# A change to a kernel

A Trainium2 kernel in raw Bass. Each change is traced through the code before it is run; then its result is given, and at the end why.

## The inputs

The reference program's inputs, by name, type and shape:

~~~text
x: float32 [2, 1024, 256]
ctx_1024: float32 [2, 154, 256]
mask_1x1xSxS2_bk1: bool [1, 1, 1024, 154]
L0_xattn_Wq: float32 [256, 1024]
L0_xattn_bq: float32 [1024]
L0_xattn_Wk: float32 [256, 1024]
L0_xattn_bk: float32 [1024]
L0_xattn_Wv: float32 [256, 1024]
L0_xattn_bv: float32 [1024]
L0_xattn_Wo: float32 [1024, 256]
L0_xattn_bo: float32 [256]
L0_ffn_norm_g: float32 [256]
L0_ffn_norm_b: float32 [256]
L0_ffn_slot_g: float32 [256]
L0_ffn_slot_b: float32 [256]
L0_ffn_scale: float32 [1]
L0_ffn_slot_embeds: float32 [16, 64, 256]
L0_ffn_Wg: float32 [16, 256, 512]
L0_ffn_bg: float32 [16, 512]
L0_ffn_Wu: float32 [16, 256, 512]
L0_ffn_bu: float32 [16, 512]
L0_ffn_Wd: float32 [16, 512, 256]
L0_ffn_bd: float32 [16, 256]
~~~

## The kernel

This version passes the check below. Parts that the changes do not touch are left out, as marked.

~~~python
from contextlib import ExitStack
import numpy as np
import concourse.bass as bass
from concourse import mybir
P = 128
F32 = mybir.dt.float32
F32R = mybir.dt.float32r
BF16 = mybir.dt.bfloat16
U8 = mybir.dt.uint8
ALU = mybir.AluOpType
ACT = mybir.ActivationFunctionType
AX = mybir.AxisListType.X
EPS = 1e-5
MASKED = -1e30
LATER_LOGITS_DVE = {'L': 1, 'A': 4}
LATER_SLOTS_ACT = {}
LATER_SLOTS_DVE = {}
LATER_SLOTS_POOL = {}
WARM = 16
LATER_LOGITS = {"E": 4}
SLOTS_HEAD = [("H", 0), ("H", 1), ("D", 0), ("MX", 1, 0), ("MB", 1, 0), ("MX", 1, 1)]
NS, NT, NA = 3, 2, 3
A_LATE = 5
STORE_LAG = 3
LATER_DVE = {"R": 3.5, "T": 0.5}
LATER_ACT = {"S": 2.5, "Q": 0.5}
STEP = "R1 LN S00 PV0 S01 T0 Q0 R0 PV1 Q1 S10 T1 T2 Y0 XN Y1 S11 xT0 xT1"
PASSES = ((0, 0), (1, 0), (0, 1))
def attention_schedule(groups, quads):
    steps = groups * quads
    order = []
    for n in range(steps + 2):
        g, q = divmod(n, quads)
        now, nxt, last, before = n < steps, n + 1 < steps, 1 <= n <= steps, n >= 2
        norm, result = q == 1 and g + 1 < groups, q == 1 and g >= 1
        parts = {"Q0": [("Q", n + 1, 0)] * nxt, "Q1": [("Q", n + 1, 1)] * nxt,
                 "S00": [("S", n, 0, 0)] * now, "S01": [("S", n, 0, 1)] * now,
                 "S10": [("S", n, 1, 0)] * now, "S11": [("S", n, 1, 1)] * now,
                 "R0": [("R", n, 0)] * now, "R1": [("R", n - 1, 1)] * last,
                 "T0": [("T", n - 1, 0)] * last, "T1": [("T", n - 1, 1)] * last, "T2": [("T", n - 1, 2)] * last,
                 "PV0": [("PV", n - 2, 0)] * before, "PV1": [("PV", n - 2, 1)] * before,
                 "LN": [("LN", g + 1)] * norm, "XN": [("XN", g + 1)] * norm,
                 "Y0": [("Y", g - 1, 0)] * result, "Y1": [("Y", g - 1, 1)] * result,
                 "xT0": [("xT", g + 1, 0)] * (q == quads - 2 and g + 1 < groups and now),
                 "xT1": [("xT", g + 1, 1)] * (q == quads - 2 and g + 1 < groups and now)}
        for part in STEP.split():
            order += parts[part]
    return order
def later(order, by):
    at = [i + by.get(ev[0], 0) for i, ev in enumerate(order)]
    return [order[i] for i in sorted(range(len(order)), key=lambda i: (at[i], i))]
def program(nc, io):
# ... lines 53 to 59 left out
    B, N, D = x.shape
    SK = ctx.shape[1]
    DM = Wq.shape[1]
    DH = 64
    E, SLOTS, _ = slot_embeds.shape
    F = Wg.shape[2]
    KD = D // P
    TILES = B * N // P
    TB = N // P
    GROUPS = TILES // 2
    PAIRS = DM // P
    QUADS = PAIRS // 2
    TAIL = SK - P
    PK = 2 * SK
    T4 = 4 * TAIL
    ES = E * SLOTS
    ST = ES // P
    FT = F // P
    DN = D + 2
    assert D == 2 * P and DM == 1024 and ES == 1024 and F == 512 and B == 2 and T4 <= P
    values = [[("V", b, c, 0), ("V", b, c, 1)] for b in range(B) for c in range(2)]
    prologue = [("cT", k) for k in range(KD)] + [("warm", WARM), ("split", 1), ("K", 0), ("K", 1), ("LN", 0), ("XN", 0)]
    prologue += [("K", p) for p in range(2, PAIRS)] + [("split", 2)] + values[0] + [("xT", 0, 0), ("xT", 0, 1)]
    prologue += values[1] + [("mask",), ("Q", 0, 0), ("Q", 0, 1)] + values[2] + values[3] + [("split", 3)]
    attention = attention_schedule(GROUPS, QUADS)
    last_q, last_y = attention.index(("Q", GROUPS * QUADS - 1, 1)), attention.index(("Y", GROUPS - 1, 0))
    tail = attention[last_q + 1:last_y]
    for t in range(ST):
        at = (t + 1) * len(tail) // ST
        tail.insert(min(at + t, len(tail)), ("seT", t))
    head = attention[:last_q + 1]
    norms = [("SA",)] + [("SB", t) for t in range(ST)]
    for k, ev in enumerate(norms):
        head.insert(head.index(("S", GROUPS // B * QUADS + 1 + k, 0, 0)), ev)
    attention = head + tail + [("N2", 0), ("N2", 1), ("N2", 2), ("x2T", 0)] + attention[last_y:]
    attention_dve = later(attention, LATER_DVE)
    attention_act = later(attention, LATER_ACT)
    logits = []
    for i in range(TILES):
        logits += [("x2T", i + 1)] * (i + 1 < TILES) + [("N2", i + 3)] * (i + 3 < TILES) + [("L", i)]
        logits += [("A", i)] * (i < TILES - A_LATE)
        logits += {TB: [("MX", 0, 0)], TB + 2: [("MB", 0, 0), ("MX", 0, 1)], TB + 4: [("MB", 0, 1)],
                   TB + 5: [("E", 0)], TB + 6: [("E", 1)], TB + 7: [("E", 2)]}.get(i, [])
    logits_act = later(logits, LATER_LOGITS)
# ... lines 104 to 115 left out
    for kind, e, *_ in experts:
        if e + 2 < E and kind == "GU":
            pieces += [(e + 2, 0), (e + 2, 1)]
        elif e + 2 < E and kind == "EO":
            pieces += [(e + 2, 2)]
    piece_no = {piece: i for i, piece in enumerate(pieces)}
# ... lines 122 to 125 left out
    acc_no, t_no, s_no, high_no = {}, {}, {}, {}
    for ev in prologue + attention + logits + slots + experts + combine:
        if ev[0] in ("cT", "K", "V", "xT", "Q", "PV", "Y", "seT", "x2T", "MX", "MB", "D", "sT", "HT", "EO", "CO"):
            acc_no[ev] = len(acc_no)
        if ev[0] == "T":
            t_no[ev] = len(t_no)
        if ev[0] == "S":
            s_no[ev] = len(s_no)
        if ev[0] in ("cT", "K", "xT", "Q", "PV", "seT", "x2T", "sT", "HT"):
            high_no[ev] = len(high_no)
    top = ExitStack()
    top.enter_context(nc.allow_non_contiguous_dma(reason="three bias vectors, one value a partition"))
    def sb(stack, name, shape, dt=F32):
        return stack.enter_context(nc.sbuf_tensor(name, shape, dt))
    def halves(stack, name, shape):
        return [sb(stack, name + "_high", shape, F32R), sb(stack, name + "_low", shape, F32R)]
    def sem(name):
        return top.enter_context(nc.semaphore(name))
# ... lines 144 to 158 left out
    att = ExitStack()
    kbd = sb(att, "kbd", [P, B, 2, PAIRS, PK], F32R)
    def small(name, half, at, shape, dt=F32):
        return nc.alloc_sbuf_tensor_at(name, shape, dt, offset=room + 4 * (half * PAIRS * PK + at))
# ... lines 163 to 181 left out
    xT = halves(att, "xT", [P, KD, 2 * P])
# ... lines 183 to 191 left out
    cT = halves(pro, "cT", [P, KD, B, SK])
# ... lines 193 to 217 left out
    at = (ST + 1) * D
# ... lines 219 to 230 left out
    RAW = 6
    w_raw = sb(ex, "w_raw", [P, RAW, 1024])
    BW = 2 * F + D
# ... lines 234 to 249 left out
    ps = top.enter_context(nc.psum_tensor("ps", [P, 8, 512], F32))
    def acc(no):
        return ps[:, NS + NT + no % NA, :]
# ... lines 253 to 261 left out
    const_pool, const_dve, mask_ready = sem("const_pool"), sem("const_dve"), sem("mask_ready")
    zeros_ready, bk_ready = sem("zeros_ready"), sem("bk_ready")
    acc_full, acc_high, acc_free = sem("acc_full"), sem("acc_high"), sem("acc_free")
    split_high, split_low, late_low = sem("split_high"), sem("split_low"), sem("late_low")
    v_ready, v_high, v_low = sem("v_ready"), sem("v_high"), sem("v_low")
    cT4_ready = sem("cT4_ready")
# ... lines 268 to 272 left out
    dve_step, pool_step = sem("dve_step"), sem("pool_step")
# ... lines 274 to 280 left out
        "w_high", "gate_low", "up_low", "down_low", "b_high", "b_low"))
    gu_full, gate_ready, hid_ready = sem("gu_full"), sem("gate_ready"), sem("hid_ready")
    c_ready, ct_full, ct_high, ct_low, out_ready = (sem(s) for s in (
        "c_ready", "ct_full", "ct_high", "ct_low", "out_ready"))
    ATT_END = acc_no[("Y", GROUPS - 1, 1)] + 1
    SLOTS_END = acc_no[("sT", B * ST - 1)] + 1
    EXPERTS_END = acc_no[("EO", E - 1)] + 1
    def wait_used(eng, ev):
        eng.wait_ge(acc_free, acc_no[ev] + 1)
    def wait_done(eng, ev):
        eng.wait_ge(acc_full, acc_no[ev] + 1)
    def weight_piece(e, w):
        return [(w_gu[s][:, e % 2, w] if w < 2 else w_d[s][:, e % 2]) for s in range(2)]
    def weight_half(i, c):
        sizes = [w[:, :, :] if i % 2 == 0 else w[:, :].rearrange("p (k n) -> p k n", k=KD) for w in (wkq, wvo)[i % 2]]
        sizes.append(wraw[:, i % 2].rearrange("p (k n) -> p k n", k=KD))
        return [w[:, :, c * 512:(c + 1) * 512] for w in sizes]
    def key_blocks(p, src):
        keys = src[:, 0:B * SK].rearrange("p (b s) -> p b s", b=B)
        return [(slice(0, DH), slice(0, SK), keys[0:DH]), (slice(DH, P), slice(SK, PK), keys[DH:P])]
    def prologue_over(eng):
        eng.wait_ge(split_low, 4)
        eng.wait_ge(late_low, 4)
        eng.wait_ge(v_low, 2 * B)
        eng.wait_ge(mask_ready, 1)
        wait_done(eng, values[-1][1])
    block = top.enter_context(nc.Block())
    @block.sync
    def _(sp):
        sp.dma_start(ctx_main[:], ctx[:, 0:P].rearrange("b p d -> p b d")).then_inc(d_ctx, 16)
        sp.dma_start(ctx_tail[:], ctx[:, P:SK].rearrange("b p d -> p b d")).then_inc(d_ctx, 16)
        weights = [w.rearrange("(k p) n -> p k n", p=P) for w in (Wk, Wv, Wq, Wo)]
        def load_weights(i):
            if i >= 2:
                sp.wait_ge(split_high, 2 * (i - 1))
                sp.wait_ge(split_low, 2 * (i - 1))
            k = weights[i].shape[1]
            if i == 0:
                for c in range(2):
                    sp.dma_start(weight_half(0, c)[2], weights[0][:, :, c * 512:(c + 1) * 512]).then_inc(d_w0[c], 16)
                return
            sp.dma_start(wraw[:, i % 2].rearrange("p (k n) -> p k n", k=k), weights[i]).then_inc(d_w[i], 16)
        load_weights(0)
        sp.dma_start(bk_c[:], bk.rearrange("(m p) -> p m", p=P)).then_inc(d_bk, 16)
        x_t = x.rearrange("b (t p) d -> p (b t) d", p=P)
        sp.dma_start(x1[:, 0:2], x_t[:, 0:2]).then_inc(d_x, 16)
        load_weights(1)
        load_weights(2)
        sp.dma_start(bq_c[:], bq.rearrange("(m p) -> p m", p=P)).then_inc(d_small, 16)
        sp.dma_start(bv_c[:], bv.rearrange("(m p) -> p m", p=P)).then_inc(d_small, 16)
        sp.dma_start(bo_b[:], bo.unsqueeze(0).to_broadcast([P, D])).then_inc(d_small, 16)
        sp.dma_start(mask_u8[:], mask.rearrange("a b (t p) k -> p (a b t) k", p=P)).then_inc(d_mask, 16)
        sp.dma_start(x1[:, 2:TILES], x_t[:, 2:TILES]).then_inc(d_x, 16)
        load_weights(3)
        sp.dma_start(gain[:], norm_g.unsqueeze(0).to_broadcast([P, D])).then_inc(d_gain, 16)
        sp.dma_start(shift[:], norm_b.unsqueeze(0).to_broadcast([P, D])).then_inc(d_gain, 16)
        sp.wait_ge(s_full, s_no[("S", GROUPS // B * QUADS - 1, 1, 1)] + 1)
# ... lines 338 to 349 left out
        for bias, at in ((bg, 0), (bu, F), (bd, 2 * F)):
# ... lines 351 to 370 left out
        for s in d_out:
            sp.wait_ge(s, 16 * TILES // 2)
    @block.gpsimd
    def _(pool):
        steps = [0]
        def link(ins):
            steps[0] += 1
            ins.then_inc(pool_step, 1)
            pool.wait_ge(pool_step, steps[0])
        link(pool.memset(ident[:], 0.0))
        link(pool.affine_select(out=ident[:], in_=ident[:], compare_op=ALU.not_equal, fill=1.0, base=0,
                                pattern=[[-1, P]], channel_multiplier=1))
        pool.tensor_copy(ident16[:], ident[:]).then_inc(const_pool, 1)
        link(pool.memset(quad_mask[:], 1.0))
        link(pool.affine_select(out=quad_mask[:], in_=quad_mask[:], compare_op=ALU.is_ge, fill=0.0, base=0,
                                pattern=[[-TAIL, 4], [0, DH]], channel_multiplier=1))
        pool.affine_select(out=quad_mask[:], in_=quad_mask[:], compare_op=ALU.is_ge, fill=0.0, base=TAIL - 1,
                           pattern=[[TAIL, 4], [0, DH]], channel_multiplier=-1).then_inc(const_pool, 1)
        for s in range(2):
            link(pool.memset(vm[s][:].rearrange("p b q (a d) -> p (b q) a d", a=3)[:, :, 1].bitcast(F32), 0.0))
        link(pool.memset(kbd[0:DH, :, :, :, SK:PK].rearrange("p b s q k -> p (b s q) k").bitcast(F32), 0.0))
        link(pool.memset(kbd[DH:P, :, :, :, 0:SK].rearrange("p b s q k -> p (b s q) k").bitcast(F32), 0.0))
        pool.engine_nop().then_inc(zeros_ready, 1)
        pool.wait_ge(const_dve, 1)
        def step(ev):
            if ev[0] == "split" and ev[1] >= 2:
                for c in range(2):
                    high, low, raw = weight_half(ev[1], c)
                    pool.wait_ge(split_high, 2 * ev[1] + c + 1)
                    pool.tensor_tensor(low, raw, high, ALU.subtract).then_inc(late_low, 1)
            elif ev[0] == "LN":
                g = ev[1]
                pool.wait_ge(var_ready, g + 1)
                link(pool.tensor_tensor(rstd[:, 0], bmv[:, :, 1], eps[:], ALU.add))
                pool.tensor_tensor(rstd[:, 1], rstd[:, 0], mhalf[:, 0:2], ALU.pow).then_inc(rstd_ready, 1)
            elif ev[0] == "XN":
                g = ev[1]
                if g == 0:
                    pool.wait_ge(d_small, 48)
                pool.wait_ge(xn_ready, g + 1)
                pool.tensor_tensor(x1[:, 2 * g:2 * g + 2], x1[:, 2 * g:2 * g + 2],
                                   bo_b[:].unsqueeze(1).to_broadcast([P, 2, D]), ALU.add).then_inc(xbo_ready, 1)
            elif ev[0] == "R":
                _, n, pp = ev
                pool.wait_ge(recip_ready, 2 * n + pp + 1)
                if n >= 2:
                    pool.wait_ge(t_full, 3 * (n - 2) + 3)
                heads = slice(2 * pp, 2 * pp + 2)
                pool.tensor_tensor(prob[:, n % 2, :, heads, :], expo[:, n % 2, pp, :, :, 0:P],
                                   prec[:, n % 2, pp].unsqueeze(3).to_broadcast([P, 2, 2, P]), ALU.mult)
                pool.tensor_tensor(prob_t[:, n % 2, :, heads, :], expo[:, n % 2, pp, :, :, P:SK],
                                   prec[:, n % 2, pp].unsqueeze(3).to_broadcast([P, 2, 2, TAIL]), ALU.mult)\
                    .then_inc(norm_ready, 1)
            elif ev[0] == "Y" and ev[2] == 1:
                g = ev[1]
                pool.wait_ge(mv2_ready, 2 * g + 2)
                v = mv2[:, 2 * g:2 * g + 2, 1]
                link(pool.tensor_tensor(norm2[:, 0], v, eps[:], ALU.add))
                link(pool.tensor_tensor(norm2[:, 1], norm2[:, 0], mhalf[:, 0:2], ALU.pow))
                link(pool.tensor_tensor(norm2[:, 2], v, norm2[:, 1], ALU.mult))
                link(pool.tensor_tensor(norm2[:, 3], norm2[:, 2], norm2[:, 1], ALU.mult))
                link(pool.tensor_tensor(norm2[:, 4], norm2[:, 3], eps[:], ALU.add))
                link(pool.tensor_tensor(norm2[:, 5], norm2[:, 4], mhalf[:, 0:2], ALU.pow))
                pool.tensor_tensor(rstd2[:, 2 * g:2 * g + 2], norm2[:, 5], norm2[:, 1], ALU.mult)\
                    .then_inc(rstd2_ready, 1)
            elif ev[0] == "SA":
                pool.wait_ge(se_var, 1)
                link(pool.tensor_tensor(srs[:, 0], smv[:, :, 1], eps[:, 0:1].to_broadcast([P, ST]), ALU.add))
                pool.tensor_tensor(srs[:, 1], srs[:, 0], mhalf[:], ALU.pow).then_inc(se_rstd, 1)
            elif ev[0] == "N2":
                i = ev[1]
                pool.wait_ge(x2_centered, i + 1)
                if i == 0:
                    pool.wait_ge(d_gain, 32)
                link(pool.tensor_tensor(x2f[:, i % 3], x2f[:, i % 3], gain[:], ALU.mult))
                pool.tensor_tensor(x2f[:, i % 3], x2f[:, i % 3], shift[:], ALU.add).then_inc(x2_ready, 1)
            elif ev[0] == "x2T":
                i = ev[1]
                pool.wait_ge(x2_high, i + 1)
                pool.tensor_tensor(x2[1][:, i, 0:D], x2f[:, i % 3], x2[0][:, i, 0:D], ALU.subtract).then_inc(x2_low, 1)
            elif ev[0] == "E":
                n = ev[1]
                b, t = divmod(n, ST)
                wait_used(pool, ("MB", b, 1))
                if n < 3:
                    wait_done(pool, ("MX", 0, 1))
                    wait_used(pool, ("seT", ST - 1))
                else:
                    pool.wait_ge(d_low, n - 2)
                pool.tensor_tensor(disp_f[n % 3][:], lsb[:, b * TB:(b + 1) * TB, t * P:(t + 1) * P],
                                   nb_b[:, b, t * P:(t + 1) * P].unsqueeze(1).to_broadcast([P, TB, P]), ALU.add)\
                    .then_inc(d_shift, 1)
        for ev in prologue + attention + logits + later(slots, LATER_SLOTS_POOL):
            step(ev)
        wait_used(pool, ("D", B * ST - 1))
        for e, w in pieces:
# ... lines 467 to 469 left out
            pool.wait_ge(w_high, i + 1)
            high, low = weight_piece(e, w)
            pool.tensor_tensor(low, w_raw[:, i % RAW].rearrange("p (k n) -> p k n", k=KD if w == 0 else FT), high,
                               ALU.subtract).then_inc(gate_low if w == 0 else down_low, 1)
    @block.scalar
    def _(act):
        def high_half(ev, dst, src, bias=0.0):
            wait_done(act, ev)
            act.activation(dst, src, ACT.Identity, bias=bias).then_inc(acc_high, 1)
        def split_weights(i):
            if i:
                act.wait_ge(d_w[i], 16)
            if i >= 2:
                wait_done(act, ("K", PAIRS - 1) if i == 2 else values[-1][1])
            for c in range(2):
                high, _, raw = weight_half(i, c)
                if i == 0:
                    act.wait_ge(d_w0[c], 16)
                act.activation(high, raw, ACT.Identity, scale=DH ** -0.5 if i == 0 else 1.0).then_inc(split_high, 1)
        def weights_high(e, w):
            i = piece_no[e, w]
            act.wait_ge(d_raw[i % RAW], 16 * (i // RAW + 1))
            if e >= 2:
                act.wait_ge(gu_full, e - 1) if w < 2 else wait_done(act, ("EO", e - 2))
            act.copy(weight_piece(e, w)[0],
                     w_raw[:, i % RAW].rearrange("p (k n) -> p k n", k=KD if w < 2 else FT)).then_inc(w_high, 1)
        split_weights(0)
        act.wait_ge(bk_ready, 1)
        def step(ev):
# ... lines 499 to 571 left out
            elif ev[0] == "H":
# ... lines 573 to 575 left out
                elif n == 0:
                    act.wait_ge(x2_low, TILES)
                else:
                    act.wait_ge(l_full, TILES)
                act.wait_ge(d_exp, n + 1)
# ... lines 581 to 597 left out
            elif ev[0] == "HT":
                e = ev[1]
                high_half(ev, hT[0][:, e % 2].rearrange("p f s -> p (f s)"), acc(no))
            elif ev[0] == "EO" and ev[1] + 2 < E:
                weights_high(ev[1] + 2, 2)
            elif ev[0] == "C":
# ... lines 604 to 607 left out
            elif ev[0] == "CT":
# ... lines 609 to 611 left out
                if k == 0:
                    for low in (gate_low, up_low, down_low):
                        act.wait_ge(low, E)
                    act.wait_ge(w_high, 3 * E)
                if i >= 2:
                    wait_done(act, ("CO", i - 2))
                act.copy(combT[0][:, i % 2, 4 * c:4 * c + 4].rearrange("p t n -> p (t n)"), ps[:, k % 4, :])\
                    .then_inc(ct_high, 1)
        for ev in prologue + attention_act + logits_act + later(slots, LATER_SLOTS_ACT):
            step(ev)
        wait_done(act, ("D", B * ST - 1))
# ... lines 623 to 628 left out
        for e, w in pieces[2:6]:
            weights_high(e, w)
        for ev in experts + combine:
            step(ev)
    @block.vector
    def _(dve):
        steps = [0]
        def link(ins):
            steps[0] += 1
            ins.then_inc(dve_step, 1)
            dve.wait_ge(dve_step, steps[0])
        def low_half(ev, dst, src, high, bias=None):
            dve.wait_ge(acc_high, high_no[ev] + 1)
            if bias is None:
                dve.tensor_tensor(dst, src, high, ALU.subtract).then_inc(acc_free, 1)
            else:
                dve.scalar_tensor_tensor(out=dst, in0=src, scalar=bias, in1=high, op0=ALU.add, op1=ALU.subtract)\
                    .then_inc(acc_free, 1)
        dve.memset(eps[:], EPS)
        dve.memset(mhalf[:], -0.5)
        dve.memset(ones[:], 1.0).then_inc(const_dve, 1)
        def split_weights(i):
            for c in range(2):
                high, low, raw = weight_half(i, c)
                dve.wait_ge(split_high, 2 * i + c + 1)
                if i == 0:
                    dve.scalar_tensor_tensor(out=low, in0=raw, scalar=DH ** -0.5, in1=high, op0=ALU.mult,
                                             op1=ALU.subtract).then_inc(split_low, 1)
                else:
                    dve.tensor_tensor(low, raw, high, ALU.subtract).then_inc(split_low, 1)
        def weights_low(e):
            i = piece_no[e, 1]
            high, low = weight_piece(e, 1)
            dve.wait_ge(w_high, i + 1)
            dve.tensor_tensor(low, w_raw[:, i % RAW].rearrange("p (k n) -> p k n", k=KD), high, ALU.subtract)\
                .then_inc(up_low, 1)
        dve.wait_ge(d_bk, 16)
        dve.tensor_scalar(bk_c[:], bk_c[:], DH ** -0.5, None, ALU.mult).then_inc(bk_ready, 1)
        split_weights(0)
        dve.wait_ge(bk_ready, 1)
        dve.wait_ge(const_pool, 2)
        def step(ev):
            no = acc_no.get(ev)
            if ev[0] == "cT":
                k = ev[1]
                low_half(ev, cT[1][:, k], acc(no)[:, 0:B * SK].rearrange("p (b s) -> p b s", b=B), cT[0][:, k])
                if k == KD - 1:
                    wait_used(dve, ev)
                    for s in range(2):
                        for kk in range(KD):
                            ins = dve.tensor_copy(cT4[s][:, kk],
                                                  cT[s][:, kk, :, P:SK].unsqueeze(2).to_broadcast([P, B, 4, TAIL]))
                    ins.then_inc(cT4_ready, 1)
            elif ev[0] == "split" and ev[1] < 2:
                split_weights(ev[1])
            elif ev[0] == "mask":
                dve.wait_ge(d_mask, 16)
                dve.tensor_scalar(maskb[:], mask_u8[:], MASKED, None, ALU.mult).then_inc(mask_ready, 1)
            elif ev[0] == "K":
                p = ev[1]
                dve.wait_ge(acc_high, high_no[ev] + 1)
                for at, cols, src in key_blocks(p, acc(no)):
                    ins = dve.scalar_tensor_tensor(out=kbd[at, :, 1, p, cols], in0=src, scalar=bk_c[at, p:p + 1],
                                                   in1=kbd[at, :, 0, p, cols], op0=ALU.add, op1=ALU.subtract)
                ins.then_inc(acc_free, 1)
            elif ev[0] == "V":
                _, b, c, t = ev
                m = 4 * b + 2 * c + t
                if t == 0:
                    src = acc(no).rearrange("p (q a d) -> p q a d", q=4, a=2)
                    view = [v[:, b, 4 * c:4 * c + 4, :].rearrange("p q (a d) -> p q a d", a=3)[:, :, 0:3:2] for v in vm]
                    dve.wait_ge(v_high, m + 1)
                    dve.tensor_tensor(view[1], src, view[0], ALU.subtract).then_inc(acc_free, 1)
                else:
                    wait_done(dve, ev)
                    if m >= 2:
                        dve.wait_ge(v_low, m // 2)
                    dve.tensor_tensor(v_f[:], acc(no)[0:T4, :].rearrange("p (q n) -> p q n", q=2),
                                      quad_mask[:].rearrange("p a d -> p (a d)").unsqueeze(1).to_broadcast([T4, 2, 4 * DH]),
                                      ALU.mult).then_inc(v_ready, 1)
                    dve.wait_ge(v_high, m + 1)
                    dve.tensor_tensor(vt[1][:, b, 2 * c:2 * c + 2, :], v_f[:], vt[0][:, b, 2 * c:2 * c + 2, :],
                                      ALU.subtract).then_inc(v_low, 1)
                    dve.wait_ge(v_low, m // 2 + 1)
                    dve.engine_nop().then_inc(acc_free, 1)
            elif ev[0] == "LN":
                g = ev[1]
                dve.wait_ge(d_x, 16 if g == 0 else 32)
                for j in range(2):
                    ins = dve.bn_stats(bst[:, j], x1[:, 2 * g + j])
                link(ins)
                for j in range(2):
                    ins = dve.bn_aggr(bmv[:, j], bst[:, j])
                ins.then_inc(var_ready, 1)
            elif ev[0] == "XN":
                g = ev[1]
                dve.wait_ge(rstd_ready, g + 1)
                dve.wait_ge(var_ready, g + 1)
                if g:
                    wait_done(dve, ("xT", g - 1, 1))
                for j in range(2):
                    ins = dve.tensor_scalar(xn[:, j], x1[:, 2 * g + j], bmv[:, j, 0:1], rstd[:, 1, j:j + 1],
                                            ALU.subtract, ALU.mult)
                ins.then_inc(xn_ready, 1)
            elif ev[0] == "xT":
                low_half(ev, xT[1][:, ev[2]], acc(no)[:, 0:2 * P], xT[0][:, ev[2]])
            elif ev[0] == "Q":
                _, n, pp = ev
# ... lines 737 to 751 left out
            elif ev[0] == "T":
# ... lines 753 to 755 left out
                if n == 0:
                    prologue_over(dve)
                rows, tiles = (P, 2) if t < 2 else (T4, 1)
                dve.tensor_tensor(pT[1][0:rows, n % 2, 2 * t:2 * t + tiles],
                                  ps[0:rows, NS + k % NT, 0:tiles * 2 * P].rearrange("p (t n) -> p t n", t=tiles),
                                  pT[0][0:rows, n % 2, 2 * t:2 * t + tiles], ALU.subtract).then_inc(t_free, 1)
            elif ev[0] == "PV":
                _, n, pp = ev
# ... lines 764 to 783 left out
            elif ev[0] == "SB":
# ... lines 785 to 789 left out
                dve.scalar_tensor_tensor(out=se[:, t], in0=se[:, t], scalar=srs[:, 1, t:t + 1], in1=sb_b[:],
                                         op0=ALU.mult, op1=ALU.add).then_inc(se_ready, 1)
            elif ev[0] == "seT":
                t = ev[1]
# ... lines 794 to 796 left out
            elif ev[0] == "N2":
# ... lines 798 to 803 left out
                dve.tensor_scalar(x2f[:, i % 3], x1[:, i], mv2[:, i, 0:1], rstd2[:, i:i + 1],
                                  ALU.subtract, ALU.mult).then_inc(x2_centered, 1)
            elif ev[0] == "x2T":
                i = ev[1]
# ... lines 808 to 824 left out
            elif ev[0] == "MX":
# ... lines 826 to 833 left out
                dve.tensor_tensor(diag[:], ident[:].unsqueeze(1).to_broadcast([P, 4, P]),
                                  part_nb.unsqueeze(2).to_broadcast([P, 4, P]), ALU.mult).then_inc(diag_ready, 1)
            elif ev[0] == "MB":
                _, b, c = ev
                wait_done(dve, ev)
                dve.tensor_copy(nb_b[:, b, c * 512:(c + 1) * 512], acc(no)).then_inc(acc_free, 1)
            elif ev[0] == "H":
                n = ev[1]
                dve.wait_ge(d_high, n + 1)
                if n == 0:
                    dve.wait_ge(l_full, TILES)
                dve.tensor_tensor(disp[1][n % 3], disp_f[n % 3][:], disp[0][n % 3], ALU.subtract).then_inc(d_low, 1)
            elif ev[0] == "D":
                n = ev[1]
# ... lines 848 to 874 left out
            elif ev[0] == "EO":
# ... lines 876 to 881 left out
                for b, at in enumerate(places):
                    ins = dve.tensor_tensor(eo[1][at], acc(no)[64 * b:64 * b + 64, 0:D], eo[0][at], ALU.subtract)
                ins.then_inc(acc_free, 1)
            elif ev[0] == "C":
# ... lines 886 to 889 left out
            elif ev[0] == "CT":
# ... lines 891 to 894 left out
                dve.tensor_tensor(combT[1][at].rearrange("p t n -> p (t n)"), ps[:, k % 4, :],
                                  combT[0][at].rearrange("p t n -> p (t n)"), ALU.subtract).then_inc(ct_low, 1)
            elif ev[0] == "CO":
                i = ev[1]
# ... lines 899 to 903 left out
                dve.scalar_tensor_tensor(out=outb[:, i % 2], in0=acc(no)[:, 0:D], scalar=crec[:, i:i + 1],
                                         in1=x1[:, i], op0=ALU.mult, op1=ALU.add).then_inc(out_ready, 1)
                dve.wait_ge(out_ready, i + 1)
                dve.engine_nop().then_inc(acc_free, 1)
        for ev in prologue + attention_dve + later(logits, LATER_LOGITS_DVE) + later(slots, LATER_SLOTS_DVE):
            step(ev)
        dve.wait_ge(d_lst, 16 * TILES)
# ... lines 911 to 917 left out
        dve.wait_ge(b_high, 1)
        dve.tensor_tensor(b_row[32:32 + E], b_raw[:], b_row[0:E], ALU.subtract).then_inc(b_low, 1)
        weights_low(1)
        for ev in experts + combine:
            step(ev)
    @block.tensor
    def _(pe):
        def bank(ev):
            no = acc_no[ev]
            if no >= NA:
                pe.wait_ge(acc_free, no - NA + 1)
            return acc(no)
        pe.wait_ge(const_pool, 1)
        pe.wait_ge(d_ctx, 32)
        def step(ev):
            if ev[0] == "warm":
                for _ in range(ev[1]):
                    pe.matmul(ps[:, 0, :], ident16[:], ident16[:].unsqueeze(1).to_broadcast([P, 4, P]),
                              start=True, stop=True)
            elif ev[0] == "cT":
                dst = bank(ev)
                k = ev[1]
                for b in range(B):
                    pe.transpose(dst[:, b * SK:b * SK + P], ctx_main[:, b, k * P:(k + 1) * P], ident[:])
                    ins = pe.transpose(dst[:, b * SK + P:(b + 1) * SK], ctx_tail[:, b, k * P:(k + 1) * P],
                                       ident[0:TAIL, 0:TAIL])
                ins.then_inc(acc_full, 1)
            elif ev[0] == "K":
                p = ev[1]
                dst = bank(ev)
                if p == 0:
                    wait_used(pe, ("cT", KD - 1))
                pe.wait_ge(split_low, 1 + p // 4)
                for n, (s, m) in enumerate(PASSES):
                    for k in range(KD):
                        ins = pe.matmul(dst[:, 0:B * SK], wkq[s][:, k, p * P:(p + 1) * P],
                                        cT[m][:, k].rearrange("p b s -> p (b s)"),
                                        start=(n == 0 and k == 0), stop=(n == 2 and k == KD - 1))
                ins.then_inc(acc_full, 1)
            elif ev[0] == "V":
                _, b, c, t = ev
                dst = bank(ev)
                pe.wait_ge(split_low, 3 + c)
                if (b, c, t) == (0, 0, 0):
                    pe.wait_ge(cT4_ready, 1)
                rows = P if t == 0 else T4
                for n, (s, m) in enumerate(PASSES):
                    for k in range(KD):
                        lhs = cT[s][:, k, b, 0:P] if t == 0 else cT4[s][:, k, b].rearrange("p a t -> p (a t)")
                        ins = pe.matmul(dst[0:rows, :], lhs, wv[m][:, k, c * F:(c + 1) * F],
                                        start=(n == 0 and k == 0), stop=(n == 2 and k == KD - 1))
                ins.then_inc(acc_full, 1)
            elif ev[0] == "xT":
                _, g, k = ev
                dst = bank(ev)
                pe.wait_ge(xn_ready, g + 1)
                for j in range(2):
                    ins = pe.transpose(dst[:, j * P:(j + 1) * P], xn[:, j, k * P:(k + 1) * P], ident[:])
                ins.then_inc(acc_full, 1)
            elif ev[0] == "Q":
                _, n, pp = ev
                g, q = divmod(n, QUADS)
                p = 2 * q + pp
                dst = bank(ev)
                wait_used(pe, ("xT", g, 1))
                if n <= QUADS:
                    pe.wait_ge(late_low, 1 + p // 4)
                for r, (s, m) in enumerate(PASSES):
                    for k in range(KD):
                        ins = pe.matmul(dst[:, 0:2 * P], wkq[s][:, k, p * P:(p + 1) * P], xT[m][:, k],
                                        start=(r == 0 and k == 0), stop=(r == 2 and k == KD - 1))
                ins.then_inc(acc_full, 1)
            elif ev[0] == "S":
                _, n, pp, j = ev
                g, q = divmod(n, QUADS)
                s_i, tile = s_no[ev], 2 * g + j
                b, p = tile // TB, 2 * q + pp
                if s_i == 0:
                    pe.wait_ge(mask_ready, 1)
                    wait_used(pe, ("K", PAIRS - 1))
                    pe.wait_ge(zeros_ready, 1)
                if s_i >= NS:
                    pe.wait_ge(s_exp, s_i - NS + 1)
                wait_used(pe, ("Q", n, pp))
                dst = ps[:, s_i % NS, 0:PK]
                pe.matmul(dst.rearrange("p (h k) -> p h k", h=2), ident16[:],
                          maskb[:, tile % TB].unsqueeze(1).to_broadcast([P, 2, SK]), start=True, stop=False)
                for r, (s, m) in enumerate(PASSES):
                    ins = pe.matmul(dst, qT[s][:, n % 2, pp, j * P:(j + 1) * P], kbd[:, b, m, p, :],
                                    start=False, stop=(r == 2))
                ins.then_inc(s_full, 1)
            elif ev[0] == "T":
# ... lines 1010 to 1014 left out
                for j in range(2):
                    if t < 2:
                        for h in range(2):
                            ins = pe.transpose(ps[:, NS + k % NT, (2 * h + j) * P:(2 * h + j + 1) * P],
                                               prob[:, n % 2, j, 2 * t + h, 0:P], ident[:])
                    else:
                        ins = pe.transpose(ps[0:T4, NS + k % NT, j * P:(j + 1) * P],
                                           prob_t[:, n % 2, j].rearrange("p h k -> p (h k)"), ident[:])
                ins.then_inc(t_full, 1)
            elif ev[0] == "PV":
                _, n, pp = ev
                g, q = divmod(n, QUADS)
                b, p = 2 * g // TB, 2 * q + pp
                dst = bank(ev)
                pe.wait_ge(t_free, t_no[("T", n, 2)] + 1)
                if n == 0:
                    pe.wait_ge(v_low, 2 * B)
                for r, (s, m) in enumerate(PASSES):
                    for h in range(2):
                        pe.matmul(dst[:, 0:2 * P], vm[s][:, b, p, h * DH:h * DH + P], pT[m][:, n % 2, 2 * pp + h],
                                  start=(r == 0 and h == 0), stop=False)
                    ins = pe.matmul(dst[:, 0:2 * P], vt[s][:, b, q, pp * P:(pp + 1) * P], pT[m][0:T4, n % 2, 4],
                                    start=False, stop=(r == 2))
                ins.then_inc(acc_full, 1)
            elif ev[0] == "Y":
                _, g, j = ev
                dst = bank(ev)
                for p in range(PAIRS):
                    if p >= PAIRS - 2:
                        wait_used(pe, ("PV", QUADS * g + QUADS - 1, p - PAIRS + 2))
                    if g == 0 and p == 0:
                        pe.wait_ge(late_low, 4)
                    for r, (s, m) in enumerate(PASSES):
                        ins = pe.matmul(dst[:, 0:D], oT[s][:, p, j * P:(j + 1) * P], wo[m][:, p],
                                        start=(p == 0 and r == 0), stop=(p == PAIRS - 1 and r == 2))
                ins.then_inc(acc_full, 1)
            elif ev[0] == "seT":
                t = ev[1]
                dst = bank(ev)
                pe.wait_ge(se_ready, t + 1)
                for k in range(KD):
                    ins = pe.transpose(dst[:, k * P:(k + 1) * P], se[:, t, k * P:(k + 1) * P], ident[:])
                ins.then_inc(acc_full, 1)
            elif ev[0] == "x2T":
                i = ev[1]
                dst = bank(ev)
                pe.wait_ge(x2_ready, i + 1)
                for k in range(KD):
                    ins = pe.transpose(dst[:, k * P:(k + 1) * P], x2f[:, i % 3, k * P:(k + 1) * P], ident[:])
                ins.then_inc(acc_full, 1)
            elif ev[0] == "L":
                i = ev[1]
                wait_used(pe, ("x2T", i))
# ... lines 1068 to 1073 left out
                for c in range(2):
                    for r, (s, m) in enumerate(PASSES):
                        for k in range(KD):
                            ins = pe.matmul(ps[:, 2 * (i % 2) + c, :], x2T[s][:, i % 2, k],
                                            seT[m][:, k, c * 512:(c + 1) * 512],
                                            start=(r == 0 and k == 0), stop=(r == 2 and k == KD - 1))
                ins.then_inc(l_full, 1)
            elif ev[0] == "MX":
# ... lines 1082 to 1094 left out
            elif ev[0] == "D":
# ... lines 1096 to 1102 left out
                for r, (s, m) in enumerate(PASSES):
                    for i in range(TB):
                        ins = pe.matmul(dst[:, 0:DN], disp[s][n % 3][:, i], x2[m][:, b * TB + i],
                                        start=(r == 0 and i == 0), stop=(r == 2 and i == TB - 1))
                ins.then_inc(acc_full, 1)
            elif ev[0] == "sT":
# ... lines 1109 to 1176 left out
        for ev in prologue + attention + logits + slots + experts + combine:
            step(ev)
    top.close()
_INS = ['x', 'ctx_1024', 'mask_1x1xSxS2_bk1', 'L0_xattn_Wq', 'L0_xattn_bq', 'L0_xattn_Wk', 'L0_xattn_bk',
# ... lines 1181 to 1183 left out
def kernel(**inputs):
# ... lines 1185 to 1190 left out
    for name in _INS:
        a = _np.ascontiguousarray(inputs[name])
        arrays[f"in_{name}_dram"] = a
        io[name] = nc.dram_tensor(f"in_{name}_dram", a.shape, _mybir.dt.from_np(a.dtype), kind="ExternalInput").ap()
    shape = inputs["x"].shape
    slots = inputs["L0_ffn_slot_embeds"].shape
    io["out"] = nc.dram_tensor("out_0_dram", shape, _mybir.dt.float32, kind="ExternalOutput").ap()
    io["logits"] = nc.dram_tensor("logits_dram", (shape[0] * shape[1], slots[0] * slots[1]),
# ... lines 1199 to 1203 left out
~~~

## The check

Each version is built for the chip and then run in the instruction-level simulator with its race detector on. The run must end, and the outputs must be finite and agree with the reference within bounds. A version can fail by a data race, a semaphore race, a deadlock, NaN or inf, wrong values, a read of memory that it has not written, or a refusal by the build. The simulator fills memory that was never written with NaN and refuses most reads of bytes that still belong to an earlier tile.

## Change 1, to the kernel above

~~~diff
--- before.py
+++ after.py
@@ -12,7 +12,9 @@
 AX = mybir.AxisListType.X
 EPS = 1e-5
 MASKED = -1e30
-LATER_LOGITS_DVE = {'L': 1, 'A': 4}
+PRO1 = [("K", 0), ("split", 1), ("zeros",), ("K", 1)]
+PRO2 = [("K", 2), ("K", 3), ("K", 4), ("LN", 0), ("K", 5), ("XN", 0), ("K", 6), ("K", 7), ("split", 2)]
+LATER_LOGITS_DVE = {"L": 1, "A": 4}
 LATER_SLOTS_ACT = {}
 LATER_SLOTS_DVE = {}
 LATER_SLOTS_POOL = {}
@@ -78,8 +80,8 @@
     DN = D + 2
     assert D == 2 * P and DM == 1024 and ES == 1024 and F == 512 and B == 2 and T4 <= P
     values = [[("V", b, c, 0), ("V", b, c, 1)] for b in range(B) for c in range(2)]
-    prologue = [("cT", k) for k in range(KD)] + [("warm", WARM), ("split", 1), ("K", 0), ("K", 1), ("LN", 0), ("XN", 0)]
-    prologue += [("K", p) for p in range(2, PAIRS)] + [("split", 2)] + values[0] + [("xT", 0, 0), ("xT", 0, 1)]
+    prologue = [("cT", k) for k in range(KD)] + [("warm", WARM)] + PRO1
+    prologue += PRO2 + values[0] + [("xT", 0, 0), ("xT", 0, 1)]
     prologue += values[1] + [("mask",), ("Q", 0, 0), ("Q", 0, 1)] + values[2] + values[3] + [("split", 3)]
     attention = attention_schedule(GROUPS, QUADS)
     last_q, last_y = attention.index(("Q", GROUPS * QUADS - 1, 1)), attention.index(("Y", GROUPS - 1, 0))
@@ -299,8 +301,7 @@
         keys = src[:, 0:B * SK].rearrange("p (b s) -> p b s", b=B)
         return [(slice(0, DH), slice(0, SK), keys[0:DH]), (slice(DH, P), slice(SK, PK), keys[DH:P])]
     def prologue_over(eng):
-        eng.wait_ge(split_low, 4)
-        eng.wait_ge(late_low, 4)
+        eng.wait_ge(late_low, 6)
         eng.wait_ge(v_low, 2 * B)
         eng.wait_ge(mask_ready, 1)
         wait_done(eng, values[-1][1])
@@ -313,7 +314,7 @@
         def load_weights(i):
             if i >= 2:
                 sp.wait_ge(split_high, 2 * (i - 1))
-                sp.wait_ge(split_low, 2 * (i - 1))
+                sp.wait_ge(*((split_low, 2) if i == 2 else (late_low, 2)))
             k = weights[i].shape[1]
             if i == 0:
                 for c in range(2):
@@ -389,11 +390,13 @@
         for s in range(2):
             link(pool.memset(vm[s][:].rearrange("p b q (a d) -> p (b q) a d", a=3)[:, :, 1].bitcast(F32), 0.0))
         link(pool.memset(kbd[0:DH, :, :, :, SK:PK].rearrange("p b s q k -> p (b s q) k").bitcast(F32), 0.0))
-        link(pool.memset(kbd[DH:P, :, :, :, 0:SK].rearrange("p b s q k -> p (b s q) k").bitcast(F32), 0.0))
-        pool.engine_nop().then_inc(zeros_ready, 1)
         pool.wait_ge(const_dve, 1)
         def step(ev):
-            if ev[0] == "split" and ev[1] >= 2:
+            if ev[0] == "zeros":
+                pool.wait_ge(late_low, 2)
+                link(pool.memset(kbd[DH:P, :, :, :, 0:SK].rearrange("p b s q k -> p (b s q) k").bitcast(F32), 0.0))
+                pool.engine_nop().then_inc(zeros_ready, 1)
+            elif ev[0] == "split":
                 for c in range(2):
                     high, low, raw = weight_half(ev[1], c)
                     pool.wait_ge(split_high, 2 * ev[1] + c + 1)
@@ -647,15 +650,6 @@
         dve.memset(eps[:], EPS)
         dve.memset(mhalf[:], -0.5)
         dve.memset(ones[:], 1.0).then_inc(const_dve, 1)
-        def split_weights(i):
-            for c in range(2):
-                high, low, raw = weight_half(i, c)
-                dve.wait_ge(split_high, 2 * i + c + 1)
-                if i == 0:
-                    dve.scalar_tensor_tensor(out=low, in0=raw, scalar=DH ** -0.5, in1=high, op0=ALU.mult,
-                                             op1=ALU.subtract).then_inc(split_low, 1)
-                else:
-                    dve.tensor_tensor(low, raw, high, ALU.subtract).then_inc(split_low, 1)
         def weights_low(e):
             i = piece_no[e, 1]
             high, low = weight_piece(e, 1)
@@ -664,7 +658,11 @@
                 .then_inc(up_low, 1)
         dve.wait_ge(d_bk, 16)
         dve.tensor_scalar(bk_c[:], bk_c[:], DH ** -0.5, None, ALU.mult).then_inc(bk_ready, 1)
-        split_weights(0)
+        for c in range(2):
+            high, low, raw = weight_half(0, c)
+            dve.wait_ge(split_high, c + 1)
+            dve.scalar_tensor_tensor(out=low, in0=raw, scalar=DH ** -0.5, in1=high, op0=ALU.mult,
+                                     op1=ALU.subtract).then_inc(split_low, 1)
         dve.wait_ge(bk_ready, 1)
         dve.wait_ge(const_pool, 2)
         def step(ev):
@@ -679,8 +677,6 @@
                             ins = dve.tensor_copy(cT4[s][:, kk],
                                                   cT[s][:, kk, :, P:SK].unsqueeze(2).to_broadcast([P, B, 4, TAIL]))
                     ins.then_inc(cT4_ready, 1)
-            elif ev[0] == "split" and ev[1] < 2:
-                split_weights(ev[1])
             elif ev[0] == "mask":
                 dve.wait_ge(d_mask, 16)
                 dve.tensor_scalar(maskb[:], mask_u8[:], MASKED, None, ALU.mult).then_inc(mask_ready, 1)
@@ -957,11 +953,13 @@
             elif ev[0] == "V":
                 _, b, c, t = ev
                 dst = bank(ev)
-                pe.wait_ge(split_low, 3 + c)
+                pe.wait_ge(split_high, 3 + c)
                 if (b, c, t) == (0, 0, 0):
                     pe.wait_ge(cT4_ready, 1)
                 rows = P if t == 0 else T4
                 for n, (s, m) in enumerate(PASSES):
+                    if m == 1:
+                        pe.wait_ge(late_low, 1 + c)
                     for k in range(KD):
                         lhs = cT[s][:, k, b, 0:P] if t == 0 else cT4[s][:, k, b].rearrange("p a t -> p (a t)")
                         ins = pe.matmul(dst[0:rows, :], lhs, wv[m][:, k, c * F:(c + 1) * F],
@@ -981,7 +979,7 @@
                 dst = bank(ev)
                 wait_used(pe, ("xT", g, 1))
                 if n <= QUADS:
-                    pe.wait_ge(late_low, 1 + p // 4)
+                    pe.wait_ge(late_low, 3 + p // 4)
                 for r, (s, m) in enumerate(PASSES):
                     for k in range(KD):
                         ins = pe.matmul(dst[:, 0:2 * P], wkq[s][:, k, p * P:(p + 1) * P], xT[m][:, k],
@@ -1043,7 +1041,7 @@
                     if p >= PAIRS - 2:
                         wait_used(pe, ("PV", QUADS * g + QUADS - 1, p - PAIRS + 2))
                     if g == 0 and p == 0:
-                        pe.wait_ge(late_low, 4)
+                        pe.wait_ge(late_low, 6)
                     for r, (s, m) in enumerate(PASSES):
                         ins = pe.matmul(dst[:, 0:D], oT[s][:, p, j * P:(j + 1) * P], wo[m][:, p],
                                         start=(p == 0 and r == 0), stop=(p == PAIRS - 1 and r == 2))
~~~

### Trace

1. The hunks, in order.
- `PRO1` and `PRO2` are new event lists, and `LATER_LOGITS_DVE` changes only its quote style.
- `prologue` now runs cT, warm, K0, split 1, zeros, K1, K2 to K4, LN0, K5, XN0, K6, K7, split 2, and then as before.
- `prologue_over` drops `split_low` 4 and raises `late_low` from 4 to 6.
- `load_weights` waits on `split_low` 2 for i == 2 and on `late_low` 2 for i == 3.
- On Pool, the memset of `kbd[DH:P, ..., 0:SK]` and the `zeros_ready` increment move into a "zeros" step, and Pool handles every split event.
- On DVE, `split_weights` is gone. Split 0 is written inline, and the split-1 branch is removed.
- On PE, V waits `split_high` 3+c, then `late_low` 1+c before the m == 1 pass. Q waits `late_low` 3+p//4, and Y waits `late_low` 6.

2. Event order. The K events still appear as 0, 1, 2, 3, 4, 5, 6, 7. Split, zeros, LN and XN are outside both the `acc_no` and `high_no` kind lists. With KD = 2, cT takes numbers 0 and 1, K0 to K7 take 2 to 9, and V starts at 10, as before. Bank rotation and the `acc_high` counts are therefore unaltered.

3. Does the new event `("zeros",)` upset an engine? DVE calls `acc_no.get(ev)`, which gives None, and no printed branch matches. PE has no such branch among its printed lines. The start of ACT's step is partly left out: kernel, step. Its visible later code uses the same `no` and kind dispatch. Pool has the branch.

4. Semaphore values. `split_high` is incremented by ACT only: split 0 gives 1, 2; split 1 gives 3, 4; split 2 gives 5, 6; split 3 gives 7, 8. `split_low` now comes only from the inline DVE loop, giving 1, 2. `late_low` comes only from Pool: split 1 gives 1, 2; split 2 gives 3, 4; split 3 gives 5, 6. The Pool wait `2 * ev[1] + c + 1` is 3, 4 for split 1, which matches ACT. The inline DVE wait `c + 1` is 1, 2, which matches `weight_half(0, c)`. Each semaphore has one incrementing engine, so no printed wait can be met by two sources.

5. Does any printed wait keep an old number? K waits `split_low` 1+p//4, at most 2, which is reachable. Q for p = 0 waits 3 and for p = 7 waits 4, the two halves of split 2. Y waits 6. `prologue_over` waits 6. No printed `split_low` wait exceeds 2. Waits inside omitted ranges cannot be checked (partly left out: kernel).

6. V on PE. For c = 0 it waits `split_high` 3, so ACT has written columns 0:512 of the high `wvo`. Passes (0,0) and (1,0) read only `wv[0]`. Before (0,1), `m == 1` makes PE wait `late_low` 1, and only then is `wv[1]` read. For c = 1 the numbers are 4 and 2. The wait falls inside an open accumulation group in `dst`; start was given once by the first matmul, and no other group uses that bank until `acc_free`. The removed wait on `split_low` 3+c also stood behind DVE's cT work, so does V lose the order on cT? K0 executes `wait_used(pe, ("cT", KD - 1))` earlier on PE, and V(0,0,0) waits `cT4_ready`. Both survive.

7. `wraw` reuse. The load of weights 2 overwrites slot 0, read by ACT (`split_high` 2) and DVE (`split_low` 2); both are awaited. The load of weights 3 overwrites slot 1, read by ACT (`split_high` 4) and now by Pool (`late_low` 2). Both readers are covered.

8. `wkq` and `wvo` reuse. ACT split 2 writes `wkq` high after K7 is done. The other reader of the old high was DVE in split 0, and K7 waited `split_low` 2, which orders it. Pool then writes `wkq` low after `split_high` 5, behind the same K7 completion. ACT split 3 writes `wvo` high after the last V. The other reader is now Pool in split 1; every V waited `late_low` 1+c in its third pass and both c values are used, so Pool's reads are finished. Pool's split-3 write follows `split_high` 7. No gap appears.

9. The moved zeros. ACT and DVE K events write `kbd[0:DH, ..., 0:SK]` and `kbd[DH:P, ..., SK:PK]`. The memset writes `[DH:P, ..., 0:SK]`, which are disjoint bytes, so running beside K1 to K7 is harmless. The first full-partition reader is S0, which waits `zeros_ready` 1. The increment stands after `link(...)` of the second memset; the first memset and both `vm` memsets were linked earlier. `vm`'s zero block is read by PV, which comes after S0 on PE. The `small` tensors are placed relative to `room`, whose definition is omitted; the visible SP wait on batch 0's final `s_full` comes after S0 and hence after the zeros.

10. Could the new order deadlock? Pool in split 1 needs ACT split 1, which follows ACT's K0. K0 on PE needs cT and `split_low` 1, both from DVE work before any Pool event; `const_pool` comes from Pool's preamble. SP issues weights 1 before any wait. Pool then passes zeros and reaches LN0. DVE at LN0 has finished K0 to K4 and needs `d_x` 16. DVE's XN0 waits `rstd_ready` 1 from Pool, whose predecessors do not need K5 or later. Pool's XN0 waits `d_small` 48; SP's earlier block is only `split_high` 2 and `split_low` 2. ACT split 2 needs `d_w[2]` and K7, while Pool's split 2 waits on ACT. SP's wait for `late_low` 2 is met by split 1. PE's V waits reach only 2, and Q comes after split 2 in Pool's order. The chain is acyclic.

11. LN0 now runs later on DVE. Its `d_x` wait of 16 may stand beside the second x load on the same semaphore. Does the move create a mixed increment? In program order both DMAs are issued by SP without a wait on `d_x` between them. The second follows `split_low` 2 through SP's i == 2 gate, and the first load is queued well before. The move changes only when DVE looks, after K4 rather than after split 1 and K1. The Trainium skill on DMA warns that in-flight DMAs sharing a semaphore can blend counts, so this trace leaves it as a small doubt, one that existed beforehand.

12. `prologue_over`: `late_low` 6 implies `split_high` 8, all raw reads by Pool and every low write. DVE's split-0 accesses are ordered through K and the final V completion. The dropped `split_low` 4 is fully replaced.

13. Operands. Pool's split 1 is a `tensor_tensor` on SBUF with an F32R output, the same form as its splits 2 and 3 on the same `wvo` tensors; no PSUM is involved. No buffer is added.

14. Weighing. No printed line leaves an access unordered or a wait unreachable. The riskiest new access is PE's read of `wv[1]`, now written by Pool, closed by `pe.wait_ge(late_low, 1 + c)`; next is S0's read of the late zeros, closed by `pe.wait_ge(zeros_ready, 1)`. Residual doubt lies in omitted waits with old counts and in `d_x`. The forecast is a pass.

Verdict before the run: it passes the check (chance of passing: 84 in 100).

### Result

The version passed the check.

## Why change 1 passed

A near version failed with a data race:

~~~text
RaceCondition: Serialization hazard (Pool instruction with Q7 core 4 writing SBUF partitions 64-79 then Pool instruction with Q7 core 0 writing SBUF partitions 64-79): the earlier instruction is Pool instruction #16 and engine Pool is only synchronized with Pool instructions through #14 when the current instruction issues; two Q7 cores both reading, or both writing, the same 16 SBUF partitions at the same time can corrupt data and hang the Pool engine (seen on trn2 hardware). Make the Pool engine wait for the earlier instruction's completion before it issues the current one.
Earlier instruction:
[cut]
~~~

From that version to this one:

~~~diff
--- before.py
+++ after.py
@@ -394,4 +394,5 @@
         def step(ev):
             if ev[0] == "zeros":
+                pool.wait_ge(late_low, 2)
                 link(pool.memset(kbd[DH:P, :, :, :, 0:SK].rearrange("p b s q k -> p (b s q) k").bitcast(F32), 0.0))
                 pool.engine_nop().then_inc(zeros_ready, 1)
~~~

The delicate place is on Pool's own queue. The split-1 step ends with two full-partition writes, `pool.tensor_tensor(low, raw, high, ALU.subtract).then_inc(late_low, 1)`. The next Pool step is the moved memset of `kbd[DH:P, :, :, :, 0:SK]`, which starts at partition 64. Cores are counted from the operand's start, so core 4 serves partitions 64-79 in the subtract and core 0 serves them in the memset.

`pool.wait_ge(late_low, 2)` keeps this right. Only Pool increments `late_low`, and 2 is reached only when both split-1 subtracts have completed. The near version lacks exactly that line. Its message names core 4 and then core 0 writing partitions 64-79, with the earlier instruction #16 and Pool synchronized only through #14. Likely #16 is the second subtract, since the last awaited Pool instruction was the linked memset of `kbd[0:DH, ...]`; the message is cut before it names the pair.

That the bytes differ does not help. The rule, from the message, is that two cores must not both read or both write the same 16 partitions at once. The Trainium skill on the GPSIMD engine adds that consecutive Pool instructions are no barrier between cores. In the kernel before the change, the memset came directly after a Pool instruction issued through `link`, which made Pool wait for its completion.

The trace in hindsight. The outcome was foreseen, but the deciding place was not examined. Step 9 clears the moved memset by disjoint bytes against the K events ("disjoint bytes, so running beside K1 to K7 is harmless"), which holds, yet it never compares the memset with Pool's preceding subtracts or mentions `pool.wait_ge(late_low, 2)`. Step 14 names PE's read of `wv[1]` as the riskiest access and so passes over this one.

One detail of step 13 is false: it puts Pool's splits 2 and 3 both on the `wvo` tensors, but `(wkq, wvo)[i % 2]` gives split 2 the `wkq` tensors, as step 8 says; only split 3 shares `wvo` with split 1. The slip does not touch the verdict. Steps 3, 5 and 9 rest partly on left-out lines: ACT's handling of the new event, omitted waits, and `room`. The pass settles these for the simulated run. It also shows no semaphore race reported on `d_x` in step 11, but leaves the chip side of that doubt open.

To carry over. When a Pool instruction whose operand starts at a nonzero partition is moved behind another Pool instruction, count the Q7 cores from each operand's start, and look for a completion wait between the two wherever different cores write the same 16 partitions, even if the bytes differ.
